# A change to a kernel

A Trainium2 kernel in raw Bass. Each change is traced through the code before it is run; then its result is given, and at the end why.

## The inputs

From the reference program:

~~~python
kernel_name = 'mk_prb_d1_jaxref_r8_18a394'
~~~

The reference program's inputs, by name, type and shape:

~~~text
L0_attn_x: float32 [8, 512, 128]
L0_attn_c_attn_w: float32 [384, 128]
L0_attn_c_attn_b: float32 [384]
L0_attn_q2l_w: float32 [32, 8]
L0_attn_q2l_b: float32 [32]
L0_attn_kv2l_w: float32 [32, 8]
L0_attn_kv2l_b: float32 [32]
L0_attn_l2o_w: float32 [8, 32]
L0_attn_l2o_b: float32 [8]
L0_attn_wqk_w: float32 [32, 32]
L0_attn_wqk_b: float32 [32]
L0_attn_cproj_w: float32 [128, 128]
L0_attn_cproj_b: float32 [128]
L0_ffn_router_w: float32 [7, 128]
L0_ffn_routing_bias: float32 [7]
L0_ffn_sw1: float32 [352, 128]
L0_ffn_sw2: float32 [128, 352]
L0_ffn_sw3: float32 [352, 128]
L0_ffn_ew1: float32 [7, 352, 128]
L0_ffn_ew2: float32 [7, 128, 352]
L0_ffn_ew3: float32 [7, 352, 128]
~~~

## The kernel

This version passes the check below. Parts that the changes do not touch are left out, as marked.

~~~python
import numpy as np
import concourse.bass as bass
from concourse import mybir
from contextlib import ExitStack
F32 = mybir.dt.float32
F32R = mybir.dt.float32r
BF16 = mybir.dt.bfloat16
I32 = mybir.dt.int32
U32 = mybir.dt.uint32
ALU = mybir.AluOpType
ACT = mybir.ActivationFunctionType
AX = mybir.AxisListType
B, T, C = 8, 512, 128
H = 16
HD = C // H
L = 32
I = 352
E = 7
P = 128
N = B * T
NT = N // P
HG = P // L
G_PER_PAIR = H // HG
PAIRS = B // 2
PT = 2 * T
QT = T // P
STEPS = PAIRS * H
GROUPS = STEPS // HG
SLOTS = 8
KROWS = 3 * L
SROWS = KROWS + 2
VW = HD + 1
PW = [T, T, T // 2, P]
POFF = [0, T, 2 * T, 2 * T + T // 2]
PCOLS = sum(PW)
IC = [P, P, I - 2 * P]
PA_USES, PB_USES = 5, 6
ETILES = NT + E - 1
ETABLE = ETILES + 2
MASKED = -3.0e38
SCALE = float(L) ** -0.5
CONSTS = ["ident", "mask", "cosr", "sinr", "sumsel", "tri", "ones", "rank", "thresh", "tileno"]
def shape_constants():
# ... lines 44 to 55 left out
    return {
        "ident": np.eye(P, dtype=np.float32),
        "mask": mask,
        "cosr": np.ascontiguousarray(np.tile(cos, (HG, 1)).astype(np.float32)),
        "sinr": np.ascontiguousarray(np.tile(sin * sign, (HG, 1)).astype(np.float32)),
# ... lines 61 to 67 left out
def build(nc, d, out):
    ctx = ExitStack()
    with ctx:
        def keep(name, shape, dt):
            return ctx.enter_context(nc.sbuf_tensor(name, shape, dt))
        def sem(name):
            return ctx.enter_context(nc.semaphore(name))
        bank = [ctx.enter_context(nc.psum_tensor(f"bank{i}", [P, 512], F32)) for i in range(8)]
        xn_rows = nc.dram_tensor("xn_rows", [N, C], F32, kind="Internal").ap()
        sorted_x = nc.dram_tensor("sorted_x", [ETABLE * P, C], F32, kind="Internal").ap()
        sorted_y = nc.dram_tensor("sorted_y", [ETILES * P, C], F32, kind="Internal").ap()
        mixed = nc.dram_tensor("mixed", [N, C], F32, kind="Internal").ap()
        ident = keep("ident_sb", [P, P], F32)
        xnT = keep("xnT", [C, N], F32)
        pos = keep("pos", [P, NT], U32)
        w_shared = keep("w_shared", [P, NT], F32)
        w_expert = keep("w_expert", [P, NT], F32)
        tile_expert = keep("tile_expert", [P, ETABLE], I32)
        attn_stack = ExitStack()
        with attn_stack:
            def sb(name, shape, dt):
                return attn_stack.enter_context(nc.sbuf_tensor(name, shape, dt))
# ... lines 90 to 107 left out
def prologue(nc, d, bank, sem, ident, xnT, pos, w_shared, w_expert, tile_expert, wf, biases, wqk, wqk_b, wvT, wout,
             const_row, cosr, sinr, mask, sumsel, xn_rows, sorted_x):
    tmp = ExitStack()
    with tmp:
        def sb(name, shape, dt):
            return tmp.enter_context(nc.sbuf_tensor(name, shape, dt))
# ... lines 114 to 145 left out
        before = sb("before", [P, E], F32)
# ... lines 147 to 182 left out
        XB = NT // 4
        X3 = d["x"].rearrange("(t p) c -> p t c", p=P)
        FOLD = [(wqk_nat[:], d["wqk_nat"]), (spread[:], d["spread"])]
        REST = [(kvT[:], d["kvT"]), (oproj[:], d["oproj"]), (bqkv[:], d["bqkv"]), (lat_b[:], d["lat_b"]),
# ... lines 187 to 191 left out
        with nc.Block() as block:
            @block.sync
            def _(sp):
                sp.dma_start(ident[:], d["ident"]).then_inc(first_in, 16)
                for i in range(4):
                    sp.dma_start(x[:, XB * i:XB * (i + 1), :], X3[:, XB * i:XB * (i + 1), :]).then_inc(x_in[i], 16)
                for dst, src in REST[4:]:
                    sp.dma_start(dst, src).then_inc(rest_in, 16)
                sp.wait_ge(xn_ready, NT)
                sp.dma_start(xn_rows.rearrange("(t p) c -> p t c", p=P), x[:]).then_inc(xn_stored, 16)
                sp.wait_ge(xn_stored, 16)
                sp.wait_ge(zero_rows, 16 * (ETABLE // 4))
            @block.gpsimd
            def _(pool):
                nc.gpsimd.memset(zeros[:], 0.0).then_inc(zeros_set, 1)
                pool.wait_ge(zeros_set, 1)
                for i in range(ETABLE // 4):
                    pool.dma_start(sorted_x[4 * P * i:4 * P * (i + 1), :].rearrange("(p a) c -> p (a c)", p=P),
                                   zeros[:]).then_inc(zero_rows, 16)
            @block.scalar
            def _(act):
                for dst, src in FOLD:
                    act.dma_start(dst, src).then_inc(fold_in, 16)
                for dst, src in REST[:4]:
                    act.dma_start(dst, src).then_inc(rest_in, 16)
                for k in range(4):
                    act.wait_ge(fold_ready, k + 1)
                    nc.scalar.copy(wf[:, k, 0, :], bank[4 + k][:]).then_inc(fold_high, 1)
                act.wait_ge(norm_step, 2)
                nc.scalar.activation(sd[:], sd[:], ACT.Sqrt).then_inc(sd_ready, 1)
                for i in range(NT // 4):
                    act.wait_ge(xt_ready, 4 * i + 4)
                    nc.scalar.copy(xnT[:, 512 * i:512 * (i + 1)], bank[i % 2][:]).then_inc(xt_copied, 1)
                act.wait_ge(l_clipped, 1)
                nc.scalar.activation(pr[:], lg[:], ACT.Exp, scale=-1.0).then_inc(neg_exp, 1)
            @block.tensor
            def _(pe):
                pe.wait_ge(fold_in, 32)
                for k in range(4):
                    nc.tensor.matmul(bank[4 + k][:], wqk_nat[:, k // 2, :], spread[:, k, :],
                                     start=True, stop=True).then_inc(fold_ready, 1)
                pe.wait_ge(rest_in, 16 * len(REST))
                for k in range(5):
                    for g in range(G_PER_PAIR):
                        at = k * G_PER_PAIR + g
                        kind, col = (k, k // 2) if k < 4 else (2, 2)
                        last = nc.tensor.matmul(bank[3][:, at:at + 1], spread[:, kind, P * g:P * (g + 1)],
                                                bqkv[:, col:col + 1], start=True, stop=True)
                last.then_inc(bias_ready, 1)
                for g in range(G_PER_PAIR):
                    last = nc.tensor.matmul(bank[2][:, 0:C], oproj[:, g, :], kvT[:, g, :],
                                            start=(g == 0), stop=(g == G_PER_PAIR - 1))
                last.then_inc(m1_ready, 1)
                pe.wait_ge(vec, 2)
                for g in range(G_PER_PAIR):
                    at = 4 * G_PER_PAIR + g
                    last = nc.tensor.matmul(bank[2][:, C:C + 1], oproj[:, g, :], biases[:, at:at + 1],
                                            start=(g == 0), stop=(g == G_PER_PAIR - 1))
                last.then_inc(o_ready, 1)
                pe.wait_ge(o_spread, 2)
                nc.tensor.matmul(bank[2][:, 2 * C:3 * C], m1T[:], cprojT[:], start=True, stop=True)
                nc.tensor.matmul(bank[2][:, 3 * C:4 * C], o_rep[:], cprojT[:], start=True,
                                 stop=True).then_inc(wout_ready, 1)
                pe.wait_ge(first_in, 16)
                for t in range(NT):
                    pe.wait_ge(xn_ready, t + 1)
                    if t % 4 == 0 and t >= 8:
                        pe.wait_ge(xt_copied, t // 4 - 1)
                    nc.tensor.transpose(bank[t // 4 % 2][:, P * (t % 4):P * (t % 4 + 1)], x[:, t, :],
                                        ident[:]).then_inc(xt_ready, 1)
                pe.wait_ge(bias_used, 1)
                for t in range(NT):
                    pe.wait_ge(xt_copied, t // 4 + 1)
                    last = nc.tensor.matmul(bank[3][:, E * t:E * (t + 1)], xnT[:, P * t:P * (t + 1)], routerT[:],
                                            start=True, stop=True)
                last.then_inc(logits_ready, 1)
                pe.wait_ge(onehot_ready, 1)
                pe.wait_ge(fold_low, 4)
                nc.tensor.matmul(bank[4][:, 0:E * NT], tri[:], oh[:].rearrange("p e t -> p (e t)"),
                                 start=True, stop=True)
                nc.tensor.matmul(bank[5][:, 0:E * NT], ones[:], oh[:].rearrange("p e t -> p (e t)"),
                                 start=True, stop=True).then_inc(prefix_ready, 1)
# ... lines 274 to 276 left out
                def chain(ins):
                    chained[0] += 1
                    ins.then_inc(vec, 1)
                    dve.wait_ge(vec, chained[0])
# ... lines 281 to 358 left out
def attention(nc, d, bank, sem, sb, ident, xnT, pos, xH, xL, wf, biases, wqk, wqk_b, wvT, wout, const_row, cosr,
# ... lines 360 to 381 left out
    S = bank[0:2]
    ST = bank[2:4]
    Y, PA, PB, M = bank[4], bank[5], bank[6], bank[7]
# ... lines 385 to 396 left out
    y_copied, z_ready, rz_ready, z_used = sem("y_copied"), sem("z_ready"), sem("rz_ready"), sem("z_used")
# ... lines 398 to 401 left out
    FIRST, LAST = -2 * HG - 2, STEPS + 5
    def chunk(n):
        G = n // HG + 2
        return (G, n % HG) if 0 <= G < GROUPS and n >= -2 * HG else (None, None)
    def split_pair(n):
        return (n + 10) // H if (n + 10) % H == 0 and (n + 10) // H < PAIRS else None
    def out_part(n):
        pair, part = n // H - 1, n % H - 1
        return (pair, part) if 0 <= pair < PAIRS and 0 <= part < 4 else (None, None)
    with nc.Block() as block:
        @block.sync
        def _(sp):
            for n in range(FIRST, LAST):
                m = n + HG
                if 0 <= m < STEPS:
                    G, h, slot = m // HG, m % HG, m % SLOTS
                    if h == 0:
                        sp.wait_ge(kh_ready, G + 1)
                        sp.wait_ge(kl_ready, G + 1)
                        sp.wait_ge(qh_ready, 2 * G + 2)
                        sp.wait_ge(pa_used, PA_USES * G + 5)
                        sp.wait_ge(pb_used, PB_USES * G + 6)
                    if m == 0:
                        sp.wait_ge(set_up, 4)
                    if m >= SLOTS:
                        sp.wait_ge(st_ready, 8 * (m - SLOTS) + 8)
                    rows = slice(L * h, L * h + L)
                    for r, (kd, qd) in enumerate(((dKH, dQH), (dKL, dQH), (dKH, dQL))):
                        sp.dma_start(Kst[L * r:L * r + L, slot, :].bitcast(F32), kd[rows, G % 2, :].bitcast(F32)).then_inc(filled[slot], 16)
                        sp.dma_start(Qst[L * r:L * r + L, slot, :].bitcast(F32), qd[rows, G % 2, :].bitcast(F32)).then_inc(filled[slot], 16)
                if 0 <= n < NT:
                    if n >= 4:
                        sp.wait_ge(row_sorted[n % 4], 16 * (n // 4))
                    sp.dma_start(xrow[:, n % 4, :], xn_rows[P * n:P * (n + 1), :]).then_inc(row_in[n % 4], 16)
                m = n + 1
                if 0 <= m < STEPS:
                    sp.wait_ge(negT_copied, m + 1)
                    if m < 2:
                        sp.wait_ge(set_up, 4)
                    if m >= SLOTS:
                        sp.wait_ge(st_ready, 8 * (m - SLOTS) + 8)
                    sp.dma_start(Qst[KROWS:SROWS, m % SLOTS, :].bitcast(F32), nmT[:, m % 2, :].bitcast(F32)).then_inc(neg_in[m % 2], 16)
                if n % H == 7 and 0 <= n < STEPS:
                    pair = n // H
                    if pair:
                        sp.wait_ge(mixed_out, 16 * pair)
                    sp.dma_start(xres[:], d["x"][PT * pair:PT * (pair + 1), :].rearrange("(t p) c -> p t c", p=P)
                                 ).then_inc(xres_in, 16)
                pair, part = out_part(n)
                if part == 3:
                    sp.wait_ge(o_added, 2 * pair + 2)
                    sp.dma_start(mixed[PT * pair:PT * (pair + 1), :].rearrange("(t p) c -> p t c", p=P),
                                 xres[:]).then_inc(mixed_out, 16)
            sp.wait_ge(mixed_out, 16 * PAIRS)
            for i in range(4):
                sp.wait_ge(row_sorted[i], 16 * (NT // 4))
        @block.gpsimd
        def _(pool):
            nc.gpsimd.memset(Kst[KROWS:P, :, :].bitcast(F32), 1.0).then_inc(set_up, 1)
            pool.wait_ge(set_up, 1)
            nc.gpsimd.memset(v[:, :, :, :, HD:VW], 1.0).then_inc(set_up, 1)
            for par in range(2):
                nc.gpsimd.memset(prob[:, par, :, POFF[1]:POFF[1] + P], 0.0).then_inc(set_up, 1)
            for n in range(FIRST, LAST):
                pair = split_pair(n)
                if pair is not None:
                    pool.wait_ge(xh_ready, pair + 1)
                    nc.gpsimd.tensor_tensor(xL[:], xnT[:, PT * pair:PT * (pair + 1)], xH[:].bitcast(F32),
                                            ALU.subtract).then_inc(xl_ready, 1)
                G, part = chunk(n)
                if part == 1:
                    pool.wait_ge(pa_used, PA_USES * G + 2)
                    pool.wait_ge(pb_used, PB_USES * G + 2)
                    nc.gpsimd.tensor_tensor(tk1[:], tk1[:], t2[:], ALU.add).then_inc(k_roped, 1)
                if part == 2:
                    pool.wait_ge(pa_used, PA_USES * G + 4)
                    pool.wait_ge(pb_used, PB_USES * G + 4)
                    nc.gpsimd.tensor_tensor(tq1[:], tq1[:], t2[:], ALU.add).then_inc(q_roped, 1)
                if part == 3:
                    pool.wait_ge(kh_ready, G + 1)
                    nc.gpsimd.tensor_tensor(dKL[:, G % 2, :], tk1[:], dKH[:, G % 2, :].bitcast(F32),
                                            ALU.subtract).then_inc(kl_ready, 1)
                if n % H == 11 and 0 <= n < STEPS:
                    pair = n // H
                    pool.wait_ge(xres_in, 16 * (pair + 1))
                    nc.gpsimd.tensor_tensor(xres[:], xres[:], const_row[:].unsqueeze(1).to_broadcast([P, 2 * QT, C]),
                                            ALU.add).then_inc(xres_const, 1)
                if 0 <= n < STEPS:
                    for j in range(QT):
                        pool.wait_ge(exp_done, 8 * n + 2 * j + 2)
                        at = POFF[j] + (P if j == 1 else 0)
                        diag = prob[:, n % 2, :, at:at + P]
                        nc.gpsimd.affine_select(out=diag, in_=diag, compare_op=ALU.is_ge, fill=0.0, base=0,
                                                pattern=[[0, 2], [1, P]], channel_multiplier=-1
                                                ).then_inc(cut_done, 1)
                if 0 <= n < NT:
                    pool.wait_ge(row_in[n % 4], 16 * (n // 4 + 1))
                    pool.indirect_dma_start(sorted_x, bass.IndirectOffsetOnAxis(pos[:, n:n + 1], 0),
                                            xrow[:, n % 4, :], None).then_inc(row_sorted[n % 4], 16)
# ... lines 501 to 554 left out
        def _(pe):
            issued = {"neg": 0, "z": 0, "yt": 0, "o": 0}
            def m_free():
                for key, s in (("neg", negT_copied), ("z", z_used), ("yt", ynT_copied), ("o", o_added)):
                    if issued[key]:
                        pe.wait_ge(s, issued[key])
            def pv(m, j):
# ... lines 562 to 576 left out
                if j == QT - 1:
                    last.then_inc(pv_done, 1)
            def project(G, part, piece):
                g = G % G_PER_PAIR
# ... lines 581 to 592 left out
                nc.tensor.matmul(bk[:], wf[:, kd, 1, cols], xH[:, xs], start=False, stop=False)
                nc.tensor.matmul(bk[:], wf[:, kd, 0, cols], xL[:, xs], start=False, stop=True).then_inc(rdy, 1)
            for n in range(FIRST, LAST):
                G, part = chunk(n)
                for i in range(8):
                    if 0 <= n + 2 < STEPS:
# ... lines 599 to 606 left out
                        nc.tensor.matmul(S[i % 2][:, 0:w],
                                         Qst[0:KROWS, m % SLOTS, T * b + P * q:T * b + P * (q + 1)],
                                         Kst[0:KROWS, m % SLOTS, T * b:T * b + w],
                                         start=True, stop=True).then_inc(s_ready, 1)
                    if 0 <= n < STEPS:
                        k = 8 * n + i
# ... lines 613 to 618 left out
                        nc.tensor.matmul(ST[i % 2][:, 0:T - q0],
                                         Kst[0:SROWS, n % SLOTS, T * b + P * j:T * b + P * (j + 1)],
                                         Qst[0:SROWS, n % SLOTS, T * b + q0:T * (b + 1)],
                                         start=True, stop=True).then_inc(st_ready, 1)
                    if 0 <= n - 1 < STEPS:
                        if i in (0, 1, 2):
# ... lines 625 to 636 left out
                    if part == 2 and i == 4:
                        pe.wait_ge(pb_used, PB_USES * G + 4)
                        for t in range(2 * QT):
                            tok = PT * (G // G_PER_PAIR) + P * t
                            g = G % G_PER_PAIR
                            last = nc.tensor.matmul(PB[:, HG * HD * t:HG * HD * (t + 1)], xnT[:, tok:tok + P],
                                                    wvT[:, HG * HD * g:HG * HD * (g + 1)], start=True, stop=True,
                                                    skip_group_check=True)
                        last.then_inc(pb_ready, 1)
                    if part == 3 and i in (4, 5):
                        f = i - 4
# ... lines 648 to 652 left out
                        nc.tensor.matmul((PA, PB)[f][:], wqk[:], tq1[:, T * f:T * (f + 1)], start=True,
                                         stop=True).then_inc((pa_ready, pb_ready)[f], 1)
                if 0 <= n - 1 < STEPS:
                    pe.wait_ge(y_copied, n)
                    m_free()
                    for q in range(QT):
                        last = nc.tensor.matmul(M[:, 2 * VW * q:2 * VW * (q + 1)], ysb[:, P * q:P * (q + 1)],
                                                sumsel[:], start=True, stop=True, skip_group_check=True)
                    last.then_inc(z_ready, 1)
                    issued["z"] += 1
                pair, part = out_part(n)
                if part in (0, 2):
                    m_free()
                    for t in range(QT):
                        last = nc.tensor.transpose(M[:, P * t:P * (t + 1)], yn[:, pair % 2, 2 * part + t, :],
                                                   ident[:])
                    last.then_inc(ynT_ready, 1)
                    issued["yt"] += 1
                if part in (1, 3):
                    m_free()
                    for t in range(QT):
                        last = nc.tensor.matmul(M[:, C * t:C * (t + 1)], yT[:, P * t:P * (t + 1)], wout[:],
                                                start=True, stop=True, skip_group_check=True)
                    last.then_inc(o_ready2, 1)
                    issued["o"] += 1
        @block.vector
        def _(dve):
# ... lines 680 to 704 left out
            for n in range(FIRST, LAST):
# ... lines 706 to 744 left out
                if 0 <= n - 1 < STEPS:
                    m = n - 1
                    Z = M[:, 0:2 * VW * QT].rearrange("p (q b c) -> p q b c", q=QT, b=2)
# ... lines 748 to 754 left out
                    nc.vector.tensor_tensor(o, Z[:, :, :, 0:HD], rz[:].unsqueeze(3).to_broadcast([P, QT, 2, HD]),
                                            ALU.mult).then_inc(z_used, 1)
                pair, part = out_part(n)
                if part in (1, 3):
                    dve.wait_ge(o_ready2, 2 * pair + part // 2 + 1)
                    dve.wait_ge(xres_const, pair + 1)
                    half = xres[:, 2 * (part - 1):2 * (part - 1) + QT, :].rearrange("p t c -> p (t c)")
                    nc.vector.tensor_tensor(half, half, M[:], ALU.add).then_inc(o_added, 1)
def experts(nc, d, bank, sem, ident, xnT, pos, w_shared, w_expert, tile_expert, sorted_x, sorted_y, mixed, out):
    tmp = ExitStack()
    with tmp:
        def sb(name, shape, dt):
            return tmp.enter_context(nc.sbuf_tensor(name, shape, dt))
        w13 = sb("w13", [C, (E + 1), 2 * I], F32)
        w2 = sb("w2", [P, (E + 1), 3, C], F32)
        xs = sb("xs", [P, 4, C], F32)
        xsT = sb("xsT", [C, 2, P], F32)
        g1 = sb("g1", [P, 2, I], F32)
        gg = sb("gg", [P, 2, I], F32)
        gT = sb("gT", [P, 2, 3, P], F32)
        ye = sb("ye", [P, 4, C], F32)
        h1 = sb("h1", [P, 2, 512], F32)
        hT = sb("hT", [P, 2, 3, 512], F32)
        acc = sb("acc", [P, NT, C], F32)
        yg = sb("yg", [P, NT, C], F32)
        w_in = sem("w_in")
        shared_in = sem("shared_in")
        xs_in = [sem(f"xs_in{i}") for i in range(4)]
        xsT_ready, xsT_copied = sem("xsT_ready"), sem("xsT_copied")
        h_ready, silu_done, gate_done = sem("h_ready"), sem("silu_done"), sem("gate_done")
        gT_ready, gT_copied, y_ready, y_copied = (sem("gT_ready"), sem("gT_copied"), sem("ye_ready"),
                                                  sem("ye_copied"))
        y_out = [sem(f"y_out{i}") for i in range(4)]
        acc_in = sem("acc_in")
        gathered = sem("gathered")
        sh_ready, sh_silu, sh_gate = sem("sh_ready"), sem("sh_silu"), sem("sh_gate")
        so_ready, so_added, e_added, out_done = sem("so_ready"), sem("so_added"), sem("e_added"), sem("out_done")
        XT, GT, YB = bank[6], bank[7], bank[4:6]
        xs_rows = sorted_x.rearrange("(t p) c -> t p c", p=P)
        sy_rows = sorted_y.rearrange("(t p) c -> t p c", p=P)
        with nc.Block() as block:
            @block.sync
            def _(sp):
                sp.dma_start(w13[:, 0:E, :], d["w13"][:, 0:E, :]).then_inc(w_in, 16)
                sp.dma_start(w2[:, 0:E, :, :], d["w2"][:, 0:E, :, :]).then_inc(w_in, 16)
                for t in range(ETILES + 1):
                    if t >= 4:
                        sp.wait_ge(xsT_ready, t - 3)
                    sp.dma_start(xs[:, t % 4, :], xs_rows[t]).then_inc(xs_in[t % 4], 16)
                    if t == 4:
                        sp.dma_start(w13[:, E, :], d["w13"][:, E, :]).then_inc(shared_in, 16)
                        sp.dma_start(w2[:, E, :, :], d["w2"][:, E, :, :]).then_inc(shared_in, 16)
                        sp.dma_start(acc[:], mixed.rearrange("(t p) c -> p t c", p=P)).then_inc(acc_in, 16)
                    if t >= 2:
                        u = t - 2
                        sp.wait_ge(y_copied, u + 1)
                        sp.dma_start(sy_rows[u], ye[:, u % 4, :]).then_inc(y_out[u % 4], 16)
                u = ETILES - 1
                sp.wait_ge(y_copied, u + 1)
                sp.dma_start(sy_rows[u], ye[:, u % 4, :]).then_inc(y_out[u % 4], 16)
                for c in range(N // 512):
                    sp.wait_ge(e_added, c + 1)
                    sp.dma_start(out[512 * c:512 * (c + 1), :].rearrange("(t p) c -> p t c", p=P),
                                 acc[:, 4 * c:4 * (c + 1), :]).then_inc(out_done, 16)
                sp.wait_ge(out_done, 16 * (N // 512))
            @block.gpsimd
            def _(pool):
                for i in range(4):
                    pool.wait_ge(y_out[i], 16 * len(range(i, ETILES, 4)))
                for t in range(NT):
                    pool.indirect_dma_start(yg[:, t, :], None, sorted_y,
                                            bass.IndirectOffsetOnAxis(pos[:, t:t + 1], 0)).then_inc(gathered, 16)
                    if t % 4 == 3:
                        pool.wait_ge(gathered, 16 * (t + 1))
            @block.scalar
            def _(act):
                for t in range(ETILES + 1):
                    act.wait_ge(xsT_ready, t + 1)
                    if t >= 2:
                        act.wait_ge(h_ready, t - 1)
                    nc.scalar.copy(xsT[:, t % 2, :], XT[:, P * (t % 2):P * (t % 2 + 1)]).then_inc(xsT_copied, 1)
                    if t:
                        u = t - 1
                        act.wait_ge(h_ready, u + 1)
                        if u >= 2:
                            act.wait_ge(gate_done, u - 1)
                        nc.scalar.activation(g1[:, u % 2, :], bank[2 * (u % 2)][:, 0:I], ACT.Silu
                                             ).then_inc(silu_done, 1)
                        act.wait_ge(y_ready, u + 1)
                        if u >= 4:
                            act.wait_ge(y_out[u % 4], 16 * (u // 4))
                        nc.scalar.copy(ye[:, u % 4, :], YB[u % 2][:, 0:C]).then_inc(y_copied, 1)
                for c in range(N // 512):
                    for k in range(3):
                        u = 3 * c + k
                        act.wait_ge(sh_ready, u + 1)
                        if u >= 2:
                            act.wait_ge(sh_gate, u - 1)
                        nc.scalar.activation(h1[0:IC[k], u % 2, :], bank[2 * (u % 2)][0:IC[k], :], ACT.Silu
                                             ).then_inc(sh_silu, 1)
            @block.tensor
            def _(pe):
                pe.wait_ge(w_in, 32)
                for t in range(ETILES + 2):
                    if t <= ETILES:
                        pe.wait_ge(xs_in[t % 4], 16 * (t // 4 + 1))
                        if t >= 1:
                            pe.wait_ge(xsT_copied, t)
                        nc.tensor.transpose(XT[:, P * (t % 2):P * (t % 2 + 1)], xs[:, t % 4, :], ident[:]
                                            ).then_inc(xsT_ready, 1)
                    if 1 <= t <= ETILES:
                        u = t - 1
                        e = pe.value_load(tile_expert[0:1, u:u + 1], min_val=0, max_val=E - 1)
                        if u >= 2:
                            pe.wait_ge(gate_done, u - 1)
                        nc.tensor.matmul(bank[2 * (u % 2)][:, 0:I], xsT[:, u % 2, :], w13[:, bass.ds(e, 1), 0:I],
                                         start=True, stop=True)
                        nc.tensor.matmul(bank[2 * (u % 2) + 1][:, 0:I], xsT[:, u % 2, :],
                                         w13[:, bass.ds(e, 1), I:2 * I], start=True, stop=True).then_inc(h_ready, 1)
                        pe.wait_ge(gate_done, u + 1)
                        if u >= 1:
                            pe.wait_ge(gT_copied, u)
                        for k in range(3):
                            last = nc.tensor.transpose(GT[0:IC[k], P * k:P * (k + 1)],
                                                       gg[:, u % 2, P * k:P * k + IC[k]], ident[:])
                        last.then_inc(gT_ready, 1)
                        pe.wait_ge(gT_copied, u + 1)
                        if u >= 2:
                            pe.wait_ge(y_copied, u - 1)
                        for k in range(3):
                            last = nc.tensor.matmul(YB[u % 2][:, 0:C], gT[0:IC[k], u % 2, k, :],
                                                    w2[0:IC[k], bass.ds(e, 1), k, :], start=(k == 0), stop=(k == 2))
                        last.then_inc(y_ready, 1)
                pe.wait_ge(shared_in, 32)
                pe.wait_ge(y_copied, ETILES)
                for c in range(N // 512):
                    for k in range(3):
                        u = 3 * c + k
                        if u >= 2:
                            pe.wait_ge(sh_gate, u - 1)
                        for half in range(2):
                            last = nc.tensor.matmul(bank[2 * (u % 2) + half][0:IC[k], :],
                                                    w13[:, E, half * I + P * k:half * I + P * k + IC[k]],
                                                    xnT[:, 512 * c:512 * (c + 1)], start=True, stop=True)
                        last.then_inc(sh_ready, 1)
                    pe.wait_ge(sh_gate, 3 * c + 3)
                    if c >= 2:
                        pe.wait_ge(so_added, c - 1)
                    for t in range(4):
                        for k in range(3):
                            last = nc.tensor.matmul(YB[c % 2][:, C * t:C * (t + 1)],
                                                    hT[0:IC[k], c % 2, k, P * t:P * (t + 1)],
                                                    w2[0:IC[k], E, k, :], start=(k == 0), stop=(k == 2),
                                                    skip_group_check=True)
                    last.then_inc(so_ready, 1)
            @block.vector
            def _(dve):
                for t in range(ETILES):
                    dve.wait_ge(silu_done, t + 1)
                    if t >= 2:
                        dve.wait_ge(gT_ready, t - 1)
                    nc.vector.tensor_tensor(gg[:, t % 2, :], g1[:, t % 2, :], bank[2 * (t % 2) + 1][:, 0:I],
                                            ALU.mult).then_inc(gate_done, 1)
                    dve.wait_ge(gT_ready, t + 1)
                    if t >= 2:
                        dve.wait_ge(y_ready, t - 1)
                    nc.vector.tensor_copy(gT[:, t % 2, 0:2, :].rearrange("p k t -> p (k t)"), GT[:, 0:2 * P])
                    nc.vector.tensor_copy(gT[0:IC[2], t % 2, 2, :], GT[0:IC[2], 2 * P:3 * P]).then_inc(gT_copied, 1)
                dve.wait_ge(acc_in, 16)
                for c in range(N // 512):
                    for k in range(3):
                        u = 3 * c + k
                        dve.wait_ge(sh_silu, u + 1)
                        if c >= 2:
                            dve.wait_ge(so_ready, c - 1)
                        nc.vector.tensor_tensor(hT[0:IC[k], c % 2, k, :], h1[0:IC[k], u % 2, :],
                                                bank[2 * (u % 2) + 1][0:IC[k], :], ALU.mult).then_inc(sh_gate, 1)
                    dve.wait_ge(so_ready, c + 1)
                    for t in range(4):
                        tt = 4 * c + t
                        last = nc.vector.scalar_tensor_tensor(acc[:, tt, :], YB[c % 2][:, C * t:C * (t + 1)],
                                                              w_shared[:, tt:tt + 1], acc[:, tt, :], ALU.mult,
                                                              ALU.add)
                    last.then_inc(so_added, 1)
                    dve.wait_ge(so_added, c + 1)
                    dve.wait_ge(gathered, 64 * (c + 1))
                    for t in range(4):
                        tt = 4 * c + t
                        last = nc.vector.scalar_tensor_tensor(acc[:, tt, :], yg[:, tt, :], w_expert[:, tt:tt + 1],
                                                              acc[:, tt, :], ALU.mult, ALU.add)
                    last.then_inc(e_added, 1)
def block_diagonal(w):
    a, b = w.shape
    out = np.zeros((H * a, H * b), w.dtype)
    for h in range(H):
        out[h * a:(h + 1) * a, h * b:(h + 1) * b] = w
    return out
def kernel(L0_attn_x, L0_attn_c_attn_w, L0_attn_c_attn_b, L0_attn_q2l_w, L0_attn_q2l_b, L0_attn_kv2l_w,
# ... lines 953 to 968 left out
    lat_b = np.stack([np.tile(z, HG) for z in (q2lb, q2lb[swap], kv2lb, kv2lb[swap], kv2lb)
# ... lines 970 to 972 left out
    w2 = np.concatenate([a(L0_ffn_ew2), a(L0_ffn_sw2)[None]])
    w13 = np.concatenate([w1, w3], axis=1).transpose(2, 0, 1)
    w2t = np.zeros((E + 1, 3 * P, C), w2.dtype)
    w2t[:, :I] = w2.transpose(0, 2, 1)
    arrays = {
# ... lines 978 to 980 left out
        "out_b": np.tile(a(L0_attn_l2o_b), H)[:, None], "cprojT": a(L0_attn_cproj_w).T,
        "cproj_b": np.broadcast_to(a(L0_attn_cproj_b), (P, C)), "routerT": a(L0_ffn_router_w).T,
        "router_b": np.broadcast_to(a(L0_ffn_routing_bias), (P, E)), "wqk_bd": wqk_bd,
        "wqk_b": np.tile(a(L0_attn_wqk_b), HG)[:, None], "wvT": cw[2 * C:].T, "w13": w13,
# ... lines 985 to 988 left out
    d = {k[3:]: nc.dram_tensor(k, z.shape, mybir.dt.from_np(z.dtype), kind="ExternalInput").ap()
         for k, z in arrays.items()}
    out = nc.dram_tensor("out_0", (N, C), F32, kind="ExternalOutput").ap()
# ... lines 992 to 995 left out
~~~

## The check

Each version is built for the chip and then run in the instruction-level simulator with its race detector on. The run must end, and the outputs must be finite and agree with the reference within bounds. A version can fail by a data race, a semaphore race, a deadlock, NaN or inf, wrong values, a read of memory that it has not written, or a refusal by the build. The simulator fills memory that was never written with NaN and refuses most reads of bytes that still belong to an earlier tile.

## Change 1, to the kernel above

~~~diff
--- before.py
+++ after.py
@@ -35,6 +35,9 @@
 PCOLS = sum(PW)
 IC = [P, P, I - 2 * P]
 PA_USES, PB_USES = 5, 6
+TC = 512
+TT = TC // P
+CHUNKS = N // TC
 ETILES = NT + E - 1
 ETABLE = ETILES + 2
 MASKED = -3.0e38
@@ -767,60 +770,54 @@
             return tmp.enter_context(nc.sbuf_tensor(name, shape, dt))
         w13 = sb("w13", [C, (E + 1), 2 * I], F32)
         w2 = sb("w2", [P, (E + 1), 3, C], F32)
-        xs = sb("xs", [P, 4, C], F32)
+        xs = sb("xs", [P, ETABLE, C], F32)
         xsT = sb("xsT", [C, 2, P], F32)
         g1 = sb("g1", [P, 2, I], F32)
         gg = sb("gg", [P, 2, I], F32)
         gT = sb("gT", [P, 2, 3, P], F32)
-        ye = sb("ye", [P, 4, C], F32)
-        h1 = sb("h1", [P, 2, 512], F32)
-        hT = sb("hT", [P, 2, 3, 512], F32)
+        ye = sb("ye", [P, ETILES, C], F32)
+        h1 = sb("h1", [P, 2, TC], F32)
+        hT = sb("hT", [P, 2, 3, TC], F32)
         acc = sb("acc", [P, NT, C], F32)
         yg = sb("yg", [P, NT, C], F32)
-        w_in = sem("w_in")
-        shared_in = sem("shared_in")
-        xs_in = [sem(f"xs_in{i}") for i in range(4)]
+        shared_in, w_in, xs_in, acc_in = sem("shared_in"), sem("w_in"), sem("xs_in"), sem("acc_in")
         xsT_ready, xsT_copied = sem("xsT_ready"), sem("xsT_copied")
         h_ready, silu_done, gate_done = sem("h_ready"), sem("silu_done"), sem("gate_done")
         gT_ready, gT_copied, y_ready, y_copied = (sem("gT_ready"), sem("gT_copied"), sem("ye_ready"),
                                                   sem("ye_copied"))
-        y_out = [sem(f"y_out{i}") for i in range(4)]
-        acc_in = sem("acc_in")
-        gathered = sem("gathered")
+        y_out, gathered = sem("y_out"), sem("gathered")
         sh_ready, sh_silu, sh_gate = sem("sh_ready"), sem("sh_silu"), sem("sh_gate")
         so_ready, so_added, e_added, out_done = sem("so_ready"), sem("so_added"), sem("e_added"), sem("out_done")
-        XT, GT, YB = bank[6], bank[7], bank[4:6]
-        xs_rows = sorted_x.rearrange("(t p) c -> t p c", p=P)
-        sy_rows = sorted_y.rearrange("(t p) c -> t p c", p=P)
+        XT, Y, GT, SY = bank[4], bank[5], bank[6:8], bank[6:8]
+        xs_rows = sorted_x.rearrange("(t p) c -> p t c", p=P)
+        sy_rows = sorted_y.rearrange("(t p) c -> p t c", p=P)
+        WL = 4
+        XL = 5
+        XW = ETABLE // XL
         with nc.Block() as block:
             @block.sync
             def _(sp):
-                sp.dma_start(w13[:, 0:E, :], d["w13"][:, 0:E, :]).then_inc(w_in, 16)
-                sp.dma_start(w2[:, 0:E, :, :], d["w2"][:, 0:E, :, :]).then_inc(w_in, 16)
-                for t in range(ETILES + 1):
-                    if t >= 4:
-                        sp.wait_ge(xsT_ready, t - 3)
-                    sp.dma_start(xs[:, t % 4, :], xs_rows[t]).then_inc(xs_in[t % 4], 16)
-                    if t == 4:
-                        sp.dma_start(w13[:, E, :], d["w13"][:, E, :]).then_inc(shared_in, 16)
-                        sp.dma_start(w2[:, E, :, :], d["w2"][:, E, :, :]).then_inc(shared_in, 16)
-                        sp.dma_start(acc[:], mixed.rearrange("(t p) c -> p t c", p=P)).then_inc(acc_in, 16)
-                    if t >= 2:
-                        u = t - 2
-                        sp.wait_ge(y_copied, u + 1)
-                        sp.dma_start(sy_rows[u], ye[:, u % 4, :]).then_inc(y_out[u % 4], 16)
-                u = ETILES - 1
-                sp.wait_ge(y_copied, u + 1)
-                sp.dma_start(sy_rows[u], ye[:, u % 4, :]).then_inc(y_out[u % 4], 16)
-                for c in range(N // 512):
+                sp.dma_start(w13[:, E, :], d["w13"][:, E, :]).then_inc(shared_in, 16)
+                sp.dma_start(w2[:, E, :, :], d["w2"][:, E, :, :]).then_inc(shared_in, 16)
+                for i in range(XL):
+                    sp.dma_start(xs[:, XW * i:XW * (i + 1), :], xs_rows[:, XW * i:XW * (i + 1), :]
+                                 ).then_inc(xs_in, 16)
+                sp.dma_start(acc[:], mixed.rearrange("(t p) c -> p t c", p=P)).then_inc(acc_in, 16)
+                for i in range(0, E, 2):
+                    j = min(i + 2, E)
+                    sp.dma_start(w13[:, i:j, :], d["w13"][:, i:j, :]).then_inc(w_in, 16)
+                    sp.dma_start(w2[:, i:j, :, :], d["w2"][:, i:j, :, :]).then_inc(w_in, 16)
+                for t in range(1, ETILES, 2):
+                    sp.wait_ge(y_copied, t + 1)
+                    sp.dma_start(sy_rows[:, t - 1:t + 1, :], ye[:, t - 1:t + 1, :]).then_inc(y_out, 16)
+                for c in range(CHUNKS):
                     sp.wait_ge(e_added, c + 1)
-                    sp.dma_start(out[512 * c:512 * (c + 1), :].rearrange("(t p) c -> p t c", p=P),
-                                 acc[:, 4 * c:4 * (c + 1), :]).then_inc(out_done, 16)
-                sp.wait_ge(out_done, 16 * (N // 512))
+                    sp.dma_start(out[TC * c:TC * (c + 1), :].rearrange("(t p) c -> p t c", p=P),
+                                 acc[:, TT * c:TT * (c + 1), :]).then_inc(out_done, 16)
+                sp.wait_ge(out_done, 16 * CHUNKS)
             @block.gpsimd
             def _(pool):
-                for i in range(4):
-                    pool.wait_ge(y_out[i], 16 * len(range(i, ETILES, 4)))
+                pool.wait_ge(y_out, 16 * (ETILES // 2))
                 for t in range(NT):
                     pool.indirect_dma_start(yg[:, t, :], None, sorted_y,
                                             bass.IndirectOffsetOnAxis(pos[:, t:t + 1], 0)).then_inc(gathered, 16)
@@ -828,23 +825,7 @@
                         pool.wait_ge(gathered, 16 * (t + 1))
             @block.scalar
             def _(act):
-                for t in range(ETILES + 1):
-                    act.wait_ge(xsT_ready, t + 1)
-                    if t >= 2:
-                        act.wait_ge(h_ready, t - 1)
-                    nc.scalar.copy(xsT[:, t % 2, :], XT[:, P * (t % 2):P * (t % 2 + 1)]).then_inc(xsT_copied, 1)
-                    if t:
-                        u = t - 1
-                        act.wait_ge(h_ready, u + 1)
-                        if u >= 2:
-                            act.wait_ge(gate_done, u - 1)
-                        nc.scalar.activation(g1[:, u % 2, :], bank[2 * (u % 2)][:, 0:I], ACT.Silu
-                                             ).then_inc(silu_done, 1)
-                        act.wait_ge(y_ready, u + 1)
-                        if u >= 4:
-                            act.wait_ge(y_out[u % 4], 16 * (u // 4))
-                        nc.scalar.copy(ye[:, u % 4, :], YB[u % 2][:, 0:C]).then_inc(y_copied, 1)
-                for c in range(N // 512):
+                def shared_silu(c):
                     for k in range(3):
                         u = 3 * c + k
                         act.wait_ge(sh_ready, u + 1)
@@ -852,42 +833,33 @@
                             act.wait_ge(sh_gate, u - 1)
                         nc.scalar.activation(h1[0:IC[k], u % 2, :], bank[2 * (u % 2)][0:IC[k], :], ACT.Silu
                                              ).then_inc(sh_silu, 1)
+                def copy_xT(t):
+                    act.wait_ge(xsT_ready, t + 1)
+                    if t >= 2:
+                        act.wait_ge(h_ready, t - 1)
+                    nc.scalar.copy(xsT[:, t % 2, :], XT[:, P * (t % 2):P * (t % 2 + 1)]).then_inc(xsT_copied, 1)
+                for c in range(CHUNKS // 2):
+                    shared_silu(c)
+                for t in range(2):
+                    copy_xT(t)
+                for t in range(ETILES + 2):
+                    if t < ETILES:
+                        act.wait_ge(h_ready, t + 1)
+                        if t >= 2:
+                            act.wait_ge(gate_done, t - 1)
+                        nc.scalar.activation(g1[:, t % 2, :], bank[2 * (t % 2)][:, 0:I], ACT.Silu
+                                             ).then_inc(silu_done, 1)
+                    if t + 2 < ETILES:
+                        copy_xT(t + 2)
+                    if t >= 2:
+                        u = t - 2
+                        act.wait_ge(y_ready, u + 1)
+                        nc.scalar.copy(ye[:, u, :], Y[:, P * (u % 2):P * (u % 2 + 1)]).then_inc(y_copied, 1)
+                for c in range(CHUNKS // 2, CHUNKS):
+                    shared_silu(c)
             @block.tensor
             def _(pe):
-                pe.wait_ge(w_in, 32)
-                for t in range(ETILES + 2):
-                    if t <= ETILES:
-                        pe.wait_ge(xs_in[t % 4], 16 * (t // 4 + 1))
-                        if t >= 1:
-                            pe.wait_ge(xsT_copied, t)
-                        nc.tensor.transpose(XT[:, P * (t % 2):P * (t % 2 + 1)], xs[:, t % 4, :], ident[:]
-                                            ).then_inc(xsT_ready, 1)
-                    if 1 <= t <= ETILES:
-                        u = t - 1
-                        e = pe.value_load(tile_expert[0:1, u:u + 1], min_val=0, max_val=E - 1)
-                        if u >= 2:
-                            pe.wait_ge(gate_done, u - 1)
-                        nc.tensor.matmul(bank[2 * (u % 2)][:, 0:I], xsT[:, u % 2, :], w13[:, bass.ds(e, 1), 0:I],
-                                         start=True, stop=True)
-                        nc.tensor.matmul(bank[2 * (u % 2) + 1][:, 0:I], xsT[:, u % 2, :],
-                                         w13[:, bass.ds(e, 1), I:2 * I], start=True, stop=True).then_inc(h_ready, 1)
-                        pe.wait_ge(gate_done, u + 1)
-                        if u >= 1:
-                            pe.wait_ge(gT_copied, u)
-                        for k in range(3):
-                            last = nc.tensor.transpose(GT[0:IC[k], P * k:P * (k + 1)],
-                                                       gg[:, u % 2, P * k:P * k + IC[k]], ident[:])
-                        last.then_inc(gT_ready, 1)
-                        pe.wait_ge(gT_copied, u + 1)
-                        if u >= 2:
-                            pe.wait_ge(y_copied, u - 1)
-                        for k in range(3):
-                            last = nc.tensor.matmul(YB[u % 2][:, 0:C], gT[0:IC[k], u % 2, k, :],
-                                                    w2[0:IC[k], bass.ds(e, 1), k, :], start=(k == 0), stop=(k == 2))
-                        last.then_inc(y_ready, 1)
-                pe.wait_ge(shared_in, 32)
-                pe.wait_ge(y_copied, ETILES)
-                for c in range(N // 512):
+                def shared_hidden(c):
                     for k in range(3):
                         u = 3 * c + k
                         if u >= 2:
@@ -895,33 +867,82 @@
                         for half in range(2):
                             last = nc.tensor.matmul(bank[2 * (u % 2) + half][0:IC[k], :],
                                                     w13[:, E, half * I + P * k:half * I + P * k + IC[k]],
-                                                    xnT[:, 512 * c:512 * (c + 1)], start=True, stop=True)
+                                                    xnT[:, TC * c:TC * (c + 1)], start=True, stop=True)
                         last.then_inc(sh_ready, 1)
+                def shared_out(c):
                     pe.wait_ge(sh_gate, 3 * c + 3)
                     if c >= 2:
                         pe.wait_ge(so_added, c - 1)
-                    for t in range(4):
+                    for t in range(TT):
                         for k in range(3):
-                            last = nc.tensor.matmul(YB[c % 2][:, C * t:C * (t + 1)],
+                            last = nc.tensor.matmul(SY[c % 2][:, C * t:C * (t + 1)],
                                                     hT[0:IC[k], c % 2, k, P * t:P * (t + 1)],
                                                     w2[0:IC[k], E, k, :], start=(k == 0), stop=(k == 2),
                                                     skip_group_check=True)
                     last.then_inc(so_ready, 1)
+                def x_transpose(t):
+                    pe.wait_ge(xs_in, 16 * XL)
+                    if t >= 2:
+                        pe.wait_ge(xsT_copied, t - 1)
+                    nc.tensor.transpose(XT[:, P * (t % 2):P * (t % 2 + 1)], xs[:, t, :], ident[:]
+                                        ).then_inc(xsT_ready, 1)
+                pe.wait_ge(shared_in, 32)
+                half_chunks = CHUNKS // 2
+                for c in range(half_chunks):
+                    shared_hidden(c)
+                    if c:
+                        shared_out(c - 1)
+                x_transpose(0)
+                x_transpose(1)
+                shared_out(half_chunks - 1)
+                pe.wait_ge(w_in, 16 * 2 * WL)
+                e_of = {}
+                for t in range(ETILES + 2):
+                    if t < ETILES:
+                        e = pe.value_load(tile_expert[0:1, t:t + 1], min_val=0, max_val=E - 1)
+                        e_of[t] = e
+                        pe.wait_ge(xsT_copied, t + 1)
+                        if t >= 2:
+                            pe.wait_ge(gate_done, t - 1)
+                        else:
+                            pe.wait_ge(sh_gate, 3 * half_chunks)
+                        nc.tensor.matmul(bank[2 * (t % 2)][:, 0:I], xsT[:, t % 2, :], w13[:, bass.ds(e, 1), 0:I],
+                                         start=True, stop=True)
+                        nc.tensor.matmul(bank[2 * (t % 2) + 1][:, 0:I], xsT[:, t % 2, :],
+                                         w13[:, bass.ds(e, 1), I:2 * I], start=True, stop=True).then_inc(h_ready, 1)
+                    if t + 2 < ETILES:
+                        x_transpose(t + 2)
+                    if 1 <= t <= ETILES:
+                        u = t - 1
+                        pe.wait_ge(gate_done, u + 1)
+                        if u >= 2:
+                            pe.wait_ge(gT_copied, u - 1)
+                        else:
+                            pe.wait_ge(so_added, half_chunks - 1 + u)
+                        for k in range(3):
+                            last = nc.tensor.transpose(GT[u % 2][0:IC[k], P * k:P * (k + 1)],
+                                                       gg[:, u % 2, P * k:P * k + IC[k]], ident[:])
+                        last.then_inc(gT_ready, 1)
+                    if t >= 2:
+                        u = t - 2
+                        pe.wait_ge(gT_copied, u + 1)
+                        if u >= 2:
+                            pe.wait_ge(y_copied, u - 1)
+                        for k in range(3):
+                            last = nc.tensor.matmul(Y[:, P * (u % 2):P * (u % 2 + 1)], gT[0:IC[k], u % 2, k, :],
+                                                    w2[0:IC[k], bass.ds(e_of[u], 1), k, :], start=(k == 0),
+                                                    stop=(k == 2), skip_group_check=True)
+                        last.then_inc(y_ready, 1)
+                pe.wait_ge(gate_done, ETILES)
+                pe.wait_ge(gT_copied, ETILES)
+                for c in range(half_chunks, CHUNKS):
+                    shared_hidden(c)
+                    if c > half_chunks:
+                        shared_out(c - 1)
+                shared_out(CHUNKS - 1)
             @block.vector
             def _(dve):
-                for t in range(ETILES):
-                    dve.wait_ge(silu_done, t + 1)
-                    if t >= 2:
-                        dve.wait_ge(gT_ready, t - 1)
-                    nc.vector.tensor_tensor(gg[:, t % 2, :], g1[:, t % 2, :], bank[2 * (t % 2) + 1][:, 0:I],
-                                            ALU.mult).then_inc(gate_done, 1)
-                    dve.wait_ge(gT_ready, t + 1)
-                    if t >= 2:
-                        dve.wait_ge(y_ready, t - 1)
-                    nc.vector.tensor_copy(gT[:, t % 2, 0:2, :].rearrange("p k t -> p (k t)"), GT[:, 0:2 * P])
-                    nc.vector.tensor_copy(gT[0:IC[2], t % 2, 2, :], GT[0:IC[2], 2 * P:3 * P]).then_inc(gT_copied, 1)
-                dve.wait_ge(acc_in, 16)
-                for c in range(N // 512):
+                def shared_gate(c):
                     for k in range(3):
                         u = 3 * c + k
                         dve.wait_ge(sh_silu, u + 1)
@@ -929,20 +950,51 @@
                             dve.wait_ge(so_ready, c - 1)
                         nc.vector.tensor_tensor(hT[0:IC[k], c % 2, k, :], h1[0:IC[k], u % 2, :],
                                                 bank[2 * (u % 2) + 1][0:IC[k], :], ALU.mult).then_inc(sh_gate, 1)
+                def shared_add(c):
                     dve.wait_ge(so_ready, c + 1)
-                    for t in range(4):
-                        tt = 4 * c + t
-                        last = nc.vector.scalar_tensor_tensor(acc[:, tt, :], YB[c % 2][:, C * t:C * (t + 1)],
-                                                              w_shared[:, tt:tt + 1], acc[:, tt, :], ALU.mult,
-                                                              ALU.add)
+                    for t in range(TT * c, TT * (c + 1)):
+                        last = nc.vector.scalar_tensor_tensor(acc[:, t, :], SY[c % 2][:, C * (t % TT):C * (t % TT + 1)],
+                                                              w_shared[:, t:t + 1], acc[:, t, :], ALU.mult, ALU.add)
                     last.then_inc(so_added, 1)
+                def expert_add(c):
                     dve.wait_ge(so_added, c + 1)
-                    dve.wait_ge(gathered, 64 * (c + 1))
-                    for t in range(4):
-                        tt = 4 * c + t
-                        last = nc.vector.scalar_tensor_tensor(acc[:, tt, :], yg[:, tt, :], w_expert[:, tt:tt + 1],
-                                                              acc[:, tt, :], ALU.mult, ALU.add)
+                    dve.wait_ge(gathered, 16 * TT * (c + 1))
+                    for t in range(TT * c, TT * (c + 1)):
+                        last = nc.vector.scalar_tensor_tensor(acc[:, t, :], yg[:, t, :], w_expert[:, t:t + 1],
+                                                              acc[:, t, :], ALU.mult, ALU.add)
                     last.then_inc(e_added, 1)
+                half_chunks = CHUNKS // 2
+                for c in range(half_chunks):
+                    shared_gate(c)
+                    if c == 1:
+                        dve.wait_ge(acc_in, 16)
+                    if c:
+                        shared_add(c - 1)
+                shared_add(half_chunks - 1)
+                for t in range(ETILES + 1):
+                    if t < ETILES:
+                        dve.wait_ge(silu_done, t + 1)
+                        if t >= 2:
+                            dve.wait_ge(gT_ready, t - 1)
+                        nc.vector.tensor_tensor(gg[:, t % 2, :], g1[:, t % 2, :], bank[2 * (t % 2) + 1][:, 0:I],
+                                                ALU.mult).then_inc(gate_done, 1)
+                    if t:
+                        u = t - 1
+                        dve.wait_ge(gT_ready, u + 1)
+                        if u >= 2:
+                            dve.wait_ge(y_ready, u - 1)
+                        nc.vector.tensor_copy(gT[:, u % 2, 0:2, :].rearrange("p k t -> p (k t)"),
+                                              GT[u % 2][:, 0:2 * P])
+                        nc.vector.tensor_copy(gT[0:IC[2], u % 2, 2, :], GT[u % 2][0:IC[2], 2 * P:3 * P]
+                                              ).then_inc(gT_copied, 1)
+                for c in range(half_chunks, CHUNKS):
+                    shared_gate(c)
+                    if c > half_chunks:
+                        shared_add(c - 1)
+                        expert_add(c - half_chunks - 1)
+                shared_add(CHUNKS - 1)
+                for c in range(half_chunks - 1, CHUNKS):
+                    expert_add(c)
 def block_diagonal(w):
     a, b = w.shape
     out = np.zeros((H * a, H * b), w.dtype)
~~~

### Trace

1. Hunks in order.
 - Constants: TC=512, TT=4, CHUNKS=8. From the file, NT=32, ETILES=38, ETABLE=40.
 - Buffers: `xs` goes from 4 to 40 slots and `ye` from 4 to 38. `h1`/`hT` keep their size. `xs_in` and `y_out` become single semaphores.
 - Banks: `XT, Y, GT, SY = bank[4], bank[5], bank[6:8], bank[6:8]`. GT gains a second bank, while Y shrinks from two banks to two column halves of one.
 - sync: shared weights first, five `xs` loads, `acc`, eight weight loads, 19 paired `ye` stores.
 - gpsimd: one `y_out` wait.
 - scalar, tensor, vector: shared chunks 0–3, then a pipelined expert loop, then shared chunks 4–7.

2. Space. Bytes per partition: w13 22528, w2 12288, xs 20480, xsT 1024, g1 and gg 5632, gT 3072, ye 19456, h1 4096, hT 12288, acc and yg 32768. The sum is 133632. The kept tensors add 17440, giving 151072, well under the roughly 208 KiB the Trainium skill gives. This closes.

3. DMA counts.
 - `w_in`: `range(0, E, 2)` gives i=0,2,4,6, two DMAs each, so 128 = `16 * 2 * WL`.
 - `xs_in`: five loads of XW=8 cover 40 slots, and the wait is 80.
 - `y_out`: t=1,3,…,37 is 19 stores, and the wait is 304 = `16 * (ETILES // 2)`.
 - Each is waited only at its full total, so no partial count from another DMA can satisfy it. `gathered` keeps its pause every four gathers, so 64·(c+1) is also exact.

4. Shared first half. PE runs hidden0, hidden1, out0, hidden2, out1, hidden3, out2, transposes 0 and 1, out3. DVE runs gate0, gate1, add0, gate2, add1, gate3, add2, add3.
 - Could gate2 block hidden2? It needs `so_ready` 1, which out0 gives earlier.
 - hidden2 at u=8 needs `sh_gate` 7, which is gate2's first step on u=6. There is no cycle.
 - add0 is preceded by `dve.wait_ge(acc_in, 16)`.
 - SY banks 6 and 7 are reused at c≥2 behind `so_added` c-1. Closed.

5. Handover to experts.
 - Matmuls for t=0,1 wait `sh_gate` 12, so banks 0–3 are drained.
 - GT[0] (bank 6, last used by out2) waits `so_added` 3, and GT[1] (bank 7, out3) waits 4. Correct.

6. Expert loop, the h and g buffers. `g1[0]` waits the same count in ACT. `gg[0]` waits `gT_ready` 19. gT for u=20 waits `y_ready` 19. `xsT[0]` for t=20 waits `h_ready` 19. All name the use two trips back, with separate banks or slots. Closed.

7. XT. The removed code had `if t >= 1: pe.wait_ge(xsT_copied, t)`, so every earlier copy had ended before the next transpose. The new code has `if t >= 2: pe.wait_ge(xsT_copied, t - 1)`. Both halves, `XT[:, 0:128]` and `XT[:, 128:256]`, lie in bank 4: 256 fp32 is 1 KiB of one 2 KiB bank. Does anything order copy 0 against transpose 1?
 - `x_transpose(0)` increments `xsT_ready` to 1, and ACT's `copy_xT(0)` may start once silu chunk 3 is through.
 - `x_transpose(1)` is the next PE instruction and waits for no `xsT_copied` at all.
 - So ACT reads bank 4, columns 0–127, on all partitions while PE may write columns 128–255 on the same partitions.
 - The bytes are disjoint, but the Trainium skill's PSUM page says a TensorE write against a ScalarE read in one bank and quadrant collides, whichever columns are touched. It says to guard by bank and quadrant.

8. Does it persist in steady state? At t=10, `x_transpose(12)` waits `xsT_copied` 11, meaning copies 0–10. PE's earlier `xsT_copied` wait in that trip is also 11. Copy 11 needs only `xsT_ready` 12 and `h_ready` 10, both already possible. No wait separates copy 11 from transpose 12. The pair is open on every middle trip.

9. Y. The old `YB[u % 2]` put even and odd u in banks 4 and 5. The new `Y[:, P * (u % 2):...]` keeps both in bank 5. PE waits `y_copied` u-1, so only copies through u-2 are done. For u=1 there is no `y_copied` wait at all. ACT's copy of u=0 waits `y_ready` 1 and reads bank 5 while PE can run u=1's three matmuls into the same bank. In the middle, u=20 waits `y_copied` 19, leaving copy 19 unordered. This is a second instance of the same fault. The values would survive a byte-level view: group u-1 is finished before `start=True` of u clears bits.

10. Liveness at the ends.
 - PE t=0 needs `xsT_copied` 1. ACT reaches copies 0 and 1 before its loop. At t=2 PE needs `xsT_copied` 3, and ACT's copy 2 needs `h_ready` 1 and `xsT_ready` 3, both given. No cycle.
 - At t=39, u=37 gives the last Y.
 - The second half waits `gate_done` 38 and `gT_copied` 38.
 - DVE's `expert_add` runs c=0,1,2 inside the loop and 3–7 after, all eight once.
 - `e_of[u]` now outlives two later `value_load` calls. How those registers are assigned is not visible, so nothing rests on it.

11. Forecast. Counts, space, slots and liveness hold. The fault is PSUM bank sharing: PE writing one half of bank 4 while ACT reads the other, first at transpose 1 against copy 0, and then bank 5 for Y. No semaphore orders either pair, so on any schedule they stay unordered. Whether accesses overlap in time depends on the run. The first failure expected is a bank conflict, reported as a data race. The remaining doubt is whether the detector works by bank or only by bytes.

Verdict before the run: it fails with a data race (chance of passing: 20 in 100).

### Result

The version failed with a data race.

~~~text
PsumBankConflict: PSUM bank conflict (core 0): Activation READ(bank4) and the earlier PE WRITE(bank4) both use PSUM bank 4, partitions 0-31, and nothing orders them: the earlier instruction is PE instruction #2626 and engine Activation is only synchronized with PE instructions through #2625.
Prior Instruction I-11825 :  PE Matmult wait:S[xs_in]>=80 out=[dt.float32@bank4_set+128:[[512, 128], [1, 128]]] in=[dt.float32@ident_sb_set:[[128, 128], [1, 128]], dt.float32@xs_set+128:[[5120, 128], [1, 128]]] start_tensor_calc=True stop_tensor_calc=True is_transpose=True tile_size=(128, 128) tile_position=(0, 0)  update:S[xsT_ready]++1
Current Instruction I-11410 : ACT TensorCopy wait:S[xsT_ready]>=1 out=[dt.float32@xsT_set:[[256, 128], [1, 128]]] in=[dt.float32@bank4_set:[[512, 128], [1, 128]]]  update:S[xsT_copied]++1
~~~

## Trying a fix

Step 7 found it: PE #2626, I-11825, is transpose 1 writing `bank4_set+128`; I-11410 is copy 0, whose `xsT_ready>=1` orders it only through #2625. With no spare bank, each writer must wait for every earlier copy. Step 9's Y pair in bank 5 needs the same.

~~~diff
--- before.py
+++ after.py
@@ -883,6 +883,6 @@
                 def x_transpose(t):
                     pe.wait_ge(xs_in, 16 * XL)
-                    if t >= 2:
-                        pe.wait_ge(xsT_copied, t - 1)
+                    if t >= 1:
+                        pe.wait_ge(xsT_copied, t)
                     nc.tensor.transpose(XT[:, P * (t % 2):P * (t % 2 + 1)], xs[:, t, :], ident[:]
                                         ).then_inc(xsT_ready, 1)
@@ -927,6 +927,6 @@
                         u = t - 2
                         pe.wait_ge(gT_copied, u + 1)
-                        if u >= 2:
-                            pe.wait_ge(y_copied, u - 1)
+                        if u >= 1:
+                            pe.wait_ge(y_copied, u)
                         for k in range(3):
                             last = nc.tensor.matmul(Y[:, P * (u % 2):P * (u % 2 + 1)], gT[0:IC[k], u % 2, k, :],
~~~

Transpose t now follows copies 0 to t-1, and Y group u follows copies 0 to u-1, so neither bank is written while ACT reads it. The new risk is deadlock: copy 0 needs silu chunk 3, already fed by PE, and in the loop trip t waits only for copies fed by trip t-1 or earlier. The values held in `e_of` could still be stale, since register assignment is not printed. A pass is expected. Chance of passing: 88 in 100.

The patched version passed the check.

The pass confirms that the two waits together leave no conflict the check finds, and that the longer waits do not deadlock; the patched version was not run on a chip. Neither hunk was tested alone, so the `Y` wait is not proven by its own run. The patch cures the fault and gives up two overlaps: transpose t with copy t-1, and `Y` group u with copy u-1.

## Why change 1 failed

The rule is from the Trainium skill's PSUM page: two engines' accesses to one bank and 32-partition quadrant must be ordered, whichever columns they touch. Before the change, `if t >= 1: pe.wait_ge(xsT_copied, t)` protected the shared `XT` bank, while `YB` had two banks. By that page an overlap on a chip raises `PSUM_COLLISION` (status 1004) and can give the reader wrong data.

The trace in hindsight. The forecast was right, and step 7 decided it. Recounting the byte total (133632 plus 17440), the semaphore totals (128, 80, 304), the transpose-12 case in step 8 and the u=20 case in step 9 gives the same numbers. Steps 1 and 11 speak of halves of a bank, which is not exact: each slice is 128 of the bank's 512 columns, a quarter, and the two together fill half of it. The result settles the doubt left in step 11: the detector does not go by bytes alone, since it objected to disjoint columns of one bank. The `Y` fault of step 9 is real in the code, but the failing run stopped before it; the patched version closes it with `pe.wait_ge(y_copied, u)`. The `e_of` remark in step 10 rested on unseen register assignment, and the verdict did not use it; the patched version keeps `e_of` and its values agree with the reference.

To carry over. When a change relaxes a wait from the previous trip to the trip before it, or folds a two-bank double buffer into two column ranges of one bank, check that the two buffers lie in different PSUM banks or different 32-partition quadrants, or that any two accesses by different engines to the shared bank and quadrant are still ordered.
